# A change to a kernel

A Trainium2 kernel in Tile for eight cores. Each change is traced through the code before it is run; then its result is given, and at the end why.

## The inputs

From the reference program:

~~~python
kernel_name = 'mk_prb_d1_jaxref_r4_b561d4'
_drawn_inputs = setup_float32
def setup_float32(seed: int=0):
    np.random.seed(seed)
    _w = jnp.asarray
    def _L0_attn_setup():
        import jax, jax.numpy as jnp
        import numpy as np
        D_MODEL = 512
        NUM_HEADS = 16
        DK = D_MODEL // NUM_HEADS
        key = jax.random.key(0)
        kx, kq, kk, kv, ko = jax.random.split(key, 5)
        s = 1.0 / np.sqrt(D_MODEL)
        return {'x': jax.random.normal(kx, (4, 512, D_MODEL), dtype=jnp.float32), 'Wq': jax.random.normal(kq, (D_MODEL, D_MODEL), dtype=jnp.float32) * s, 'Wk': jax.random.normal(kk, (D_MODEL, D_MODEL), dtype=jnp.float32) * s, 'Wv': jax.random.normal(kv, (D_MODEL, D_MODEL), dtype=jnp.float32) * s, 'Wo': jax.random.normal(ko, (D_MODEL, D_MODEL), dtype=jnp.float32) * s}
    _L0_attn_in = _L0_attn_setup()
    def _L0_ffn_setup():
        import jax, jax.numpy as jnp
        import numpy as np
        B, S, H, I = (1, 64, 512, 1536)
        def _quantized_matmul(x, w, scale):
            wq = w.astype(jnp.float8_e4m3fn).astype(x.dtype)
            y = jnp.einsum('bsi,io->bso', x, wq)
            return y * scale
        key = jax.random.key(0)
        ks = jax.random.split(key, 7)
        return {'x': jax.random.normal(ks[0], (B, S, H), dtype=jnp.float32), 'gate_w': jax.random.normal(ks[1], (H, I), dtype=jnp.float32) * 0.02, 'up_w': jax.random.normal(ks[2], (H, I), dtype=jnp.float32) * 0.02, 'down_w': jax.random.normal(ks[3], (I, H), dtype=jnp.float32) * 0.02, 'gate_scale': jax.random.uniform(ks[4], (I,), dtype=jnp.float32, minval=0.5, maxval=1.5), 'up_scale': jax.random.uniform(ks[5], (I,), dtype=jnp.float32, minval=0.5, maxval=1.5), 'down_scale': jax.random.uniform(ks[6], (H,), dtype=jnp.float32, minval=0.5, maxval=1.5)}
    _L0_ffn_in = _L0_ffn_setup()
    _d = {'L0_attn_x': _L0_attn_in['x'], 'L0_attn_Wq': _L0_attn_in['Wq'], 'L0_attn_Wk': _L0_attn_in['Wk'], 'L0_attn_Wv': _L0_attn_in['Wv'], 'L0_attn_Wo': _L0_attn_in['Wo'], 'L0_ffn_gate_w': _L0_ffn_in['gate_w'], 'L0_ffn_up_w': _L0_ffn_in['up_w'], 'L0_ffn_down_w': _L0_ffn_in['down_w'], 'L0_ffn_gate_scale': _L0_ffn_in['gate_scale'], 'L0_ffn_up_scale': _L0_ffn_in['up_scale'], 'L0_ffn_down_scale': _L0_ffn_in['down_scale']}
    _x0 = _d['L0_attn_x']
    _d['L0_attn_x'] = jax.random.normal(jax.random.fold_in(jax.random.key(0), 1), (4, 1024, 512), dtype=_x0.dtype)
    del _x0
    return _d
def setup_float32(seed=0):
    import zlib
    import numpy as np
    out = dict(_drawn_inputs(seed))
    spreads = {}
    factors = {}
    for name, (base, spread) in spreads.items():
        noise = np.random.default_rng([zlib.crc32(name.encode()), seed]).standard_normal(out[name].shape)
        drawn = base * np.exp(spread * noise) if base else spread * noise
        out[name] = jnp.asarray(drawn.astype(out[name].dtype))
    for name, factor in factors.items():
        out[name] = (out[name] * factor).astype(out[name].dtype)
    return out
def setup_inputs():
    return {k: jnp.asarray(v).astype(jnp.bfloat16) for k, v in setup_float32(0).items()}
~~~

## The kernel

This version passes the check below.

~~~python
import contextlib
from concourse import mybir
import concourse.bass as bass
from concourse.masks import make_identity
from concourse.libnrt import PhysicalAddress, get_dma_mask_from_physical, logical_to_physical_core_id
BF = mybir.dt.bfloat16
F32 = mybir.dt.float32
I16 = mybir.dt.int16
I32 = mybir.dt.int32
AX = mybir.AxisListType
ALU = mybir.AluOpType
ACT = mybir.ActivationFunctionType
GROUPS = [list(range(8))]
def input_shard_spec():
    return {
        "L0_attn_x": (("core_a", "core_b"), None, None),
        "L0_attn_Wq": ("hbm", None),
        "L0_attn_Wk": ("hbm", None),
        "L0_attn_Wv": ("hbm", None),
        "L0_ffn_gate_w": (("core_a", "core_b"), "hbm"),
        "L0_ffn_up_w": (("core_a", "core_b"), "hbm"),
        "L0_ffn_down_w": (("core_a", "core_b"), "hbm"),
        "L0_ffn_gate_scale": ("hbm",),
        "L0_ffn_up_scale": ("hbm",),
        "L0_ffn_down_scale": ("hbm",),
    }
ROUNDS = {
    0: [[(0, 0, 0, 512)], [(1, 128, 0, 384), (3, 384, 384, 128)], [(2, 256, 0, 256)]],
    1: [[(0, 0, 0, 512)], [(1, 0, 0, 512)], [(2, 0, 0, 512)], [(3, 0, 0, 512)], [(4, 0, 0, 512)],
        [(5, 128, 0, 384), (7, 384, 384, 128)], [(6, 256, 0, 256)]],
}
def phys_of(arm, r):
    return logical_to_physical_core_id(arm.logical - arm.logical % 8 + r, arm.node_id_4, trn_type="TRN2")
def route(arm, src, dst):
    return get_dma_mask_from_physical(phys_of(arm, src), phys_of(arm, dst))
def ones_in(mask):
    return bin(mask).count("1")
def kernel(tc, ins, outs):
    with tc.manual_schedule(engines=None):
        kernel_body(tc, ins, outs)
def kernel_body(tc, ins, outs):
    nc = tc.nc
    x = ins["L0_attn_x"]
    out = outs[0]
    with contextlib.ExitStack() as st:
        sb = st.enter_context(tc.tile_pool(name="sb", bufs=1))
        work = st.enter_context(tc.tile_pool(name="work", bufs=3))
        ppool = st.enter_context(tc.tile_pool(name="pp", bufs=10))
        ps = st.enter_context(tc.tile_pool(name="ps", bufs=4, space=bass.MemoryType.PSUM))
        pss = st.enter_context(tc.tile_pool(name="pss", bufs=1, space=bass.MemoryType.PSUM))
        early_st = contextlib.ExitStack()
        early = early_st.enter_context(tc.tile_pool(name="early", bufs=1))
        x_sb = sb.tile([128, 8, 512], BF, name="x_sb")
        wnat = {n: early.tile([128, 2, 512], BF, name=n + "n") for n in ("Wq", "Wk", "Wv")}
        def loadx(eng, t, n):
            eng.dma_start(out=x_sb[:, t:t + n, :],
                          in_=x[0, 128 * t:128 * (t + n), :].rearrange("(t p) d -> p t d", p=128))
        def loadw(eng, n):
            eng.dma_start(out=wnat[n][:], in_=ins["L0_attn_" + n][:, :].rearrange("(t p) d -> p t d", p=128))
        loadx(nc.sync, 0, 1)
        loadx(nc.scalar, 1, 1)
        loadx(nc.sync, 2, 1)
        loadx(nc.scalar, 3, 1)
        loadw(nc.sync, "Wq")
        loadw(nc.scalar, "Wk")
        gl = early.tile([128, 768], BF, name="gl")
        ul = early.tile([128, 768], BF, name="ul")
        dl = early.tile([128, 3, 256], BF, name="dl")
        gsb = early.tile([128, 768], BF, name="gsb")
        usb = early.tile([128, 768], BF, name="usb")
        dsb = early.tile([128, 256], BF, name="dsb")
        won = early.tile([128, 4, 2, 256], BF, name="won")
        wo_v = ins["L0_attn_Wo"][:, :].rearrange("(t p) d -> p t d", p=128)
        loadx(nc.sync, 4, 2)
        loadx(nc.scalar, 6, 2)
        nc.sync.dma_start(out=gl[:], in_=ins["L0_ffn_gate_w"][:, :])
        nc.sync.dma_start(out=gsb[:], in_=ins["L0_ffn_gate_scale"][:].partition_broadcast(128))
        nc.sync.dma_start(out=ul[:], in_=ins["L0_ffn_up_w"][:, :])
        loadw(nc.sync, "Wv")
        nc.sync.dma_start(out=usb[:], in_=ins["L0_ffn_up_scale"][:].partition_broadcast(128))
        nc.sync.dma_start(out=dl[:], in_=ins["L0_ffn_down_w"][:, :].rearrange("(a p) d -> p a d", p=128))
        nc.sync.dma_start(out=dsb[:], in_=ins["L0_ffn_down_scale"][:].partition_broadcast(128))
        ident = sb.tile([128, 128], BF, name="ident")
        make_identity(nc, ident[:])
        mhalf = sb.tile([128, 1], F32, name="mhalf")
        nc.gpsimd.memset(mhalf[:], -0.5)
        warm = sb.tile([128, 1], F32, name="warm")
        nc.scalar.activation(out=warm[:], in_=mhalf[:], func=ACT.Exp)
        V = sb.tile([128, 8, 8, 33], BF, name="V")
        nc.gpsimd.memset(V[:, :, :, 32:33], 1.0)
        pid = nc.partition_id()
        h = pid % 2
        nc.sync.dma_start(out=won[:, :, 0, :], in_=wo_v[:, :, bass.ds(h * 256, 256)])
        nc.sync.dma_start(out=won[:, :, 1, :], in_=wo_v[:, :, bass.ds((1 - h) * 256, 256)])
        gq = sb.tile([128, 768], BF, name="gq")
        uq = sb.tile([128, 768], BF, name="uq")
        dq = sb.tile([128, 3, 256], BF, name="dq")
        gw = sb.tile([128, 8, 768], BF, name="gw")
        uw = sb.tile([128, 8, 768], BF, name="uw")
        dw = sb.tile([128, 8, 768], BF, name="dw")
        snd = [sb.tile([128, 256], BF, name=f"snd{j}") for j in range(4)]
        rcv = [sb.tile([128, 256], BF, name=f"rcv{j}") for j in range(4)]
        osb = [sb.tile([128, 512], BF, name=f"osb{j}") for j in range(4)]
        og = [sb.tile([128, 7, 512], BF, name=f"og{j}") for j in range(4)]
        shared = [t[:] for t in (gw, uw, dw, *rcv, *og)]
        cc = st.enter_context(tc.collective(replica_groups=GROUPS, shared_outs=shared, sems=12))
        def bcast(dst, src, k):
            cc.remote_dma_broadcast_einops(dst, src, remote_sem=cc.sems[k], repeat="R p f -> S p R f")
            cc.wait_inc(cc.sems[k], 16, acquire=[dst])
        def send(arm, dst_ap, src_ap, k, dst):
            me = arm.logical % 8
            pa = PhysicalAddress.from_phys(phys_of(arm, dst))
            cc.remote_dma(dst_ap, src_ap, remote_sem=cc.sems[k], pid=pa.pnc, routing_id=pa.rid,
                          dma_engine_mask=route(arm, me, dst))
        def evac(dst, src, eng):
            if eng == "v":
                nc.vector.tensor_copy(dst, src)
            else:
                nc.scalar.copy(dst, src)
        wT = {n: sb.tile([128, 4, 256], BF, name=n + "T") for n in wnat}
        WoT = sb.tile([128, 4, 512], BF, name="WoT")
        def transpose4(dst, src, eng):
            p = ps.tile([128, 4, 128], BF, name="tp", tag="ps")
            for k in range(4):
                nc.tensor.transpose(p[:, k, :], src[:, 128 * k:128 * k + 128], ident[:])
            evac(dst, p[:], eng)
        def transpose_w(n, o, eng):
            transpose4(wT[n][:, :, 128 * o:128 * o + 128], wnat[n][:, o, :], eng)
        def transpose_wo(o, eng):
            transpose4(WoT[:, :, 128 * o:128 * o + 128], won[:, o].rearrange("p s c -> p (s c)"), eng)
        xnT = sb.tile([128, 4, 1024], BF, name="xnT")
        xown = sb.tile([128, 4, 4, 128], BF, name="xown")
        mvs, rss, xns = {}, {}, {}
        s6s, ves = {}, {}
        def ln_stats(t):
            s6s[t] = work.tile([128, 6], F32, name="s6")
            nc.vector.bn_stats(s6s[t][:], x_sb[:, t, :])
        def ln_aggr(t):
            mvs[t] = work.tile([128, 2], F32, name="mv", bufs=4)
            nc.vector.bn_aggr(mvs[t][:], s6s[t][:])
        def ln_rstd(t):
            ve = work.tile([128, 1], F32, name="ve")
            nc.vector.tensor_scalar(ve[:], mvs[t][:, 1:2], 1e-5, None, op0=ALU.add)
            rss[t] = work.tile([128, 1], F32, name="rs", bufs=4)
            nc.gpsimd.tensor_tensor(rss[t][:], ve[:], mhalf[:], op=ALU.pow)
        def ln_norm(t):
            xns[t] = early.tile([128, 512], BF, name="xn", bufs=6)
            nc.vector.tensor_scalar(xns[t][:], x_sb[:, t, :], mvs[t][:, 0:1], rss[t][:], op0=ALU.subtract, op1=ALU.mult)
        def ln_t(t, eng):
            transpose4(xnT[:, :, 128 * t:128 * t + 128], xns[t][:], eng)
        QTT = sb.tile([128, 2048], BF, name="QTT")
        KTT = sb.tile([128, 2048], BF, name="KTT")
        QT = [QTT[:, 0:1024], QTT[:, 1024:2048]]
        KT = [KTT[:, 0:1024], KTT[:, 1024:2048]]
        def qk(n, dst, g, lo, w, eng):
            p = ps.tile([128, 512], F32, name="mm", tag="ps")
            for k in range(4):
                nc.tensor.matmul(p[:, 0:w], lhsT=wT[n][:, k, 128 * g:128 * g + 128], rhs=xnT[:, k, lo:lo + w],
                                 start=(k == 0), stop=(k == 3))
            evac(dst[g][:, lo:lo + w], p[:, 0:w], eng)
        def vproj(t, eng):
            p = ps.tile([128, 256], F32, name="mmv", tag="ps")
            for k in range(4):
                nc.tensor.matmul(p[:], lhsT=xnT[:, k, 128 * t:128 * t + 128], rhs=wT["Wv"][:, k, :],
                                 start=(k == 0), stop=(k == 3))
            evac(V[:, t, :, 0:32], p[:].rearrange("p (h d) -> p h d", h=8), eng)
        MAGIC = float(1.5 * 2.0 ** 20)
        qtmp = {}
        def quant_a(src, nm):
            e = early.tile([128, 768], I16, name="qe")
            nc.vector.tensor_scalar(e[:], src.bitcast(I16), 0x7F80, None, op0=ALU.bitwise_and)
            qtmp[nm] = e2 = early.tile([128, 768], BF, name="qe2", bufs=2)
            nc.vector.tensor_scalar(e2[:], e[:].bitcast(BF), 2.0 ** -6, MAGIC, op0=ALU.max, op1=ALU.mult)
        def quant_b(src, nm, eng):
            t = early.tile([128, 768], F32, name="qt")
            eng.tensor_tensor(t[:], src, qtmp[nm][:], op=ALU.add)
            qtmp[nm, "r"] = r = early.tile([128, 768], BF, name="qr")
            eng.tensor_tensor(r[:], t[:], qtmp[nm][:], op=ALU.subtract)
        def quant_c(dst, scale, nm):
            r = qtmp[nm, "r"]
            rv = r[:].rearrange("p (a c) -> p a c", a=3) if nm == "d" else r[:]
            nc.vector.tensor_tensor(dst, rv, scale, op=ALU.mult)
        Pt = {}
        def score_round(g, c, ri):
            rnd = ROUNDS[c][ri]
            s = pss.tile([128, 4, 512], F32, name="sc")
            for (kt, qo, po, w) in rnd:
                for hh in range(4):
                    r = slice(32 * hh, 32 * hh + 32)
                    nc.tensor.matmul(s[:, hh, po:po + w], lhsT=KT[g][r, 128 * kt:128 * kt + 128],
                                     rhs=QT[g][r, 512 * c + qo:512 * c + qo + w], start=True, stop=True)
            wt = sum(z[3] for z in rnd)
            pt = ppool.tile([128, 4, 512], BF, name="pt")
            nc.scalar.activation(out=pt[:, :, 0:wt], in_=s[:, :, 0:wt], func=ACT.Exp, scale=float(32 ** -0.5))
            for (kt, qo, po, w) in rnd:
                if kt >= 4 * c:
                    nc.gpsimd.affine_select(out=pt[:, :, po:po + 128], in_=pt[:, :, po:po + 128],
                                            pattern=[[0, 4], [1, 128]], compare_op=ALU.is_ge, fill=0.0,
                                            base=0, channel_multiplier=-1)
                Pt[g, c, kt] = (pt, po - qo)
        RC = sb.tile([128, 2, 8, 4, 1], F32, name="RC")
        an = sb.tile([128, 8, 2, 4, 32], BF, name="an")
        anf = an[:].rearrange("p t g h d -> p (t g h) d")
        def av(g, t0):
            c = t0 // 4
            p = ps.tile([128, 2, 4, 33], F32, name="av", tag="ps")
            for b in range(2):
                t = t0 + b
                for hh in range(4):
                    for kt in range(t + 1):
                        pt, d = Pt[g, c, kt]
                        q0 = 128 * (t - 4 * c) + d
                        nc.tensor.matmul(p[:, b, hh, :], lhsT=pt[:, hh, q0:q0 + 128], rhs=V[:, kt, 4 * g + hh, :],
                                         start=(kt == 0), stop=(kt == t))
            rc = RC[:, g, t0:t0 + 2]
            nc.vector.reciprocal(rc, p[:, :, :, 32:33])
            nc.vector.tensor_tensor(an[:, t0:t0 + 2, g], p[:, :, :, 0:32], rc.to_broadcast([128, 2, 4, 32]), op=ALU.mult)
        onec = sb.tile([128, 1], BF, name="onec")
        nc.gpsimd.memset(onec[:], 1.0)
        N_SUMS = 128 * 64
        def check_sums():
            rc = RC[:].rearrange("p g t h o -> p (g t h o)")
            lo = work.tile([128, 64], F32, name="lo")
            nc.vector.tensor_scalar(lo[:], rc, 1e-30, None, op0=ALU.is_ge)
            ok = work.tile([128, 64], BF, name="ok")
            nc.vector.scalar_tensor_tensor(ok[:], rc, 1e20, lo[:], op0=ALU.is_le, op1=ALU.mult)
            return ok
        def count_sums(ok):
            p = ps.tile([1, 64], F32, name="cnt", tag="ps")
            nc.tensor.matmul(p[:], lhsT=onec[:], rhs=ok[:], start=True, stop=True)
            cnt = work.tile([1, 1], I32, name="cnti")
            with nc.allow_low_precision("a count below 2**14"):
                nc.vector.tensor_reduce(cnt[:], p[:], axis=AX.X, op=ALU.add)
            return cnt
        def attention_true_max():
            sc = float(32 ** -0.5)
            ki = ppool.tile([128, 1024], I32, name="ki", tag="pt")
            nc.gpsimd.iota(ki[:], pattern=[[1, 1024]], base=0, channel_multiplier=-1)
            kp = ppool.tile([128, 1024], F32, name="kp", tag="pt")
            nc.vector.tensor_copy(kp[:], ki[:])
            with tc.For_i(0, 2, 1, hint_engines=()) as g:
                first = work.tile([128, 1], F32, name="first")
                nc.vector.memset(first[:], 0.0)
                with tc.For_i(0, 8, 1, hint_engines=()) as t:
                    pen = ppool.tile([128, 1024], F32, name="pen", tag="pt")
                    nc.vector.tensor_scalar(pen[:], kp[:], first[:], -3.0e38, op0=ALU.is_gt, op1=ALU.mult)
                    nc.vector.tensor_scalar(first[:], first[:], 128.0, None, op0=ALU.add)
                    for hh in range(4):
                        r = slice(32 * hh, 32 * hh + 32)
                        s = pss.tile([128, 2, 512], F32, name="sc")
                        sp = s[:].rearrange("p a b -> p (a b)")
                        qkh = ppool.tile([32, 1152], BF, name="qkh", tag="pt")
                        nc.vector.tensor_copy(qkh[:, 0:128], QTT[r, bass.ds(g * 1024 + t * 128, 128)])
                        nc.vector.tensor_copy(qkh[:, 128:1152], KTT[r, bass.ds(g * 1024, 1024)])
                        for c in range(2):
                            nc.tensor.matmul(s[:, c, :], lhsT=qkh[:, 0:128], rhs=qkh[:, 128 + 512 * c:640 + 512 * c],
                                             start=True, stop=True)
                        sf = ppool.tile([128, 1024], F32, name="sf", tag="pt")
                        nc.vector.tensor_tensor(sf[:], sp, pen[:], op=ALU.add)
                        nb = work.tile([128, 1], F32, name="nb")
                        nc.vector.tensor_reduce(nb[:], sf[:], axis=AX.X, op=ALU.max)
                        nc.vector.tensor_scalar(nb[:], nb[:], -sc, None, op0=ALU.mult)
                        pr = ppool.tile([128, 1024], BF, name="pr", tag="pt")
                        nc.scalar.activation(out=pr[:], in_=sf[:], func=ACT.Exp, scale=sc, bias=nb[:])
                        tp = ps.tile([128, 8, 128], BF, name="tpp", tag="ps")
                        for kt in range(8):
                            nc.tensor.transpose(tp[:, kt, :], pr[:, 128 * kt:128 * kt + 128], ident[:])
                        prT = ppool.tile([128, 8, 128], BF, name="prT", tag="pt")
                        nc.vector.tensor_copy(prT[:], tp[:])
                        pa = ps.tile([128, 33], F32, name="pa", tag="ps")
                        for kt in range(8):
                            nc.tensor.matmul(pa[:].unsqueeze(1), lhsT=prT[:, kt, :], rhs=V[:, kt, bass.ds(g * 4 + hh, 1), :],
                                             start=(kt == 0), stop=(kt == 7))
                        rc = work.tile([128, 1], F32, name="rc1")
                        nc.vector.reciprocal(rc[:], pa[:, 32:33])
                        nc.vector.tensor_scalar(anf[:, bass.ds(t * 8 + g * 4 + hh, 1), :], pa[:, 0:32].unsqueeze(1), rc[:], None,
                                                op0=ALU.mult)
        keep = {}
        def exchange(j):
            p = ps.tile([128, 2, 2, 128], BF, name="tpa", tag="ps")
            for b in range(2):
                for g in range(2):
                    nc.tensor.transpose(p[:, b, g, :], an[:, 2 * j + b, g].rearrange("p h d -> p (h d)"), ident[:])
            pv = p[:].rearrange("p b g q -> p b (g q)")
            keep[j] = late.tile([128, 256], BF, name=f"keep{j}")
            nc.vector.tensor_copy(snd[j][:].unsqueeze(1), pv[:, bass.ds(1 - h, 1), :])
            nc.vector.tensor_copy(keep[j][:].unsqueeze(1), pv[:, bass.ds(h, 1), :])
        def exchange_send(js):
            for arm in tc.SwitchCoreId([mybir.EngineType.Pool], n=256):
                me = arm.logical % 8
                for j in js:
                    send(arm, rcv[j][:], snd[j][:], 3 + j, me ^ 1)
                for j in js:
                    cc.wait_inc(cc.sems[3 + j], ones_in(route(arm, me ^ 1, me)), acquire=[rcv[j][:]])
        gwv = gw[:].rearrange("p (k s) c -> p k s c", k=4)
        uwv = uw[:].rearrange("p (k s) c -> p k s c", k=4)
        dwv = dw[:].rearrange("p (r s) (a c) -> p r a s c", r=4, a=3)
        xo = xown[:].rearrange("p k j t -> p k (j t)")
        hT = []
        pgs = {}
        def take_own(k):
            nc.vector.tensor_copy(xown[:, k].unsqueeze(2),
                                  xnT[:, k, :].rearrange("p (j s t) -> p j s t", j=4, s=2)[:, :, bass.ds(h, 1), :])
        def ffn_gate(m):
            hf, cc0 = m // 6, (m % 6) * 128
            pgs[m] = pg = ps.tile([128, 512], F32, name="mmg", tag="ps")
            for k in range(4):
                nc.tensor.matmul(pg[:], lhsT=gwv[:, k, hf, cc0:cc0 + 128], rhs=xo[:, k, :], start=(k == 0), stop=(k == 3))
            th = work.tile([128, 512], F32, name="th", bufs=2)
            nc.scalar.activation(out=th[:], in_=pg[:], func=ACT.Tanh, scale=0.5)
            sg = pgs[m] = work.tile([128, 512], F32, name="sg", bufs=2)
            nc.vector.scalar_tensor_tensor(sg[:], th[:], 1.0, pg[:], op0=ALU.add, op1=ALU.mult)
        def ffn_up(m):
            hf, cc0 = m // 6, (m % 6) * 128
            pu = ps.tile([128, 512], F32, name="mmu", tag="ps")
            for k in range(4):
                nc.tensor.matmul(pu[:], lhsT=uwv[:, k, hf, cc0:cc0 + 128], rhs=xo[:, k, :], start=(k == 0), stop=(k == 3))
            nc.vector.scalar_tensor_tensor(hT[m][:], pgs[m][:], 0.5, pu[:], op0=ALU.mult, op1=ALU.mult)
        def final(j, lo, w):
            p = ps.tile([128, 512], F32, name="mmo", tag="ps")
            pv = p[:, 0:w] if w < 512 else p[:].rearrange("p (s c) -> p s c", s=2)
            for m in range(12):
                rhs = dwv[:, m // 3, m % 3, lo // 256, :] if w < 512 else dwv[:, m // 3, m % 3, :, :]
                nc.tensor.matmul(pv, lhsT=hT[m][:, 128 * j:128 * j + 128], rhs=rhs, start=(m == 0), stop=False)
            for k in range(4):
                src = keep[j] if k < 2 else rcv[j]
                nc.tensor.matmul(p[:, 0:w], lhsT=src[:, 128 * (k % 2):128 * (k % 2) + 128], rhs=WoT[:, k, lo:lo + w],
                                 start=False, stop=(k == 3))
            nc.vector.tensor_tensor(osb[j][:, lo:lo + w].unsqueeze(1), p[:, 0:w].unsqueeze(1),
                                    x_sb[:, bass.ds(2 * j + h, 1), lo:lo + w], op=ALU.add)
        def out_send(j, lo, w, k):
            ov = out[:, 256 * j:256 * j + 256, lo:lo + w].rearrange("b (s p) d -> p b s d", p=128)
            hi = lo + w
            for arm in tc.SwitchCoreId([mybir.EngineType.Pool, mybir.EngineType.SP, mybir.EngineType.Activation], n=256):
                me = arm.logical % 8
                if me:
                    send(arm, og[j][:, me - 1, lo:hi], osb[j][:, lo:hi], k, 0)
                else:
                    cc.wait_entry_barrier(synchronizes=[])
                    cc.wait_inc(cc.sems[k], sum(ones_in(route(arm, r, 0)) for r in range(1, 8)), acquire=[og[j][:, :, lo:hi]])
                    nc.sync.dma_start(out=out[0, 256 * j:256 * j + 128, lo:hi], in_=osb[j][:, lo:hi])
                    nc.sync.dma_start(out=ov[:, 1:4, 0, :], in_=og[j][:, 1:7:2, lo:hi])
                    nc.scalar.dma_start(out=ov[:, :, 1, :], in_=og[j][:, 0:7:2, lo:hi])
        warm_ps = pss.tile([128, 4, 512], F32, name="sc")
        wv_ = warm_ps[:].rearrange("p a b -> p (a b)").bitcast(BF)
        def spin(n):
            for i in range(n):
                nc.tensor.transpose(wv_[:, 128 * (i % 8):128 * (i % 8) + 128], ident[:], ident[:])
        spin(32)
        ln_stats(0)
        ln_stats(1)
        ln_aggr(0)
        ln_stats(2)
        ln_rstd(0)
        ln_aggr(1)
        ln_rstd(1)
        ln_stats(3)
        ln_norm(0)
        ln_aggr(2)
        ln_norm(1)
        ln_rstd(2)
        ln_aggr(3)
        ln_rstd(3)
        ln_norm(2)
        ln_norm(3)
        ln_stats(4)
        ln_stats(5)
        ln_aggr(4)
        ln_stats(6)
        ln_rstd(4)
        ln_aggr(5)
        ln_rstd(5)
        transpose_w("Wq", 0, "s")
        spin(8)
        transpose_w("Wk", 0, "s")
        spin(4)
        ln_t(0, "s")
        spin(4)
        ln_t(1, "s")
        spin(6)
        transpose_w("Wq", 1, "s")
        transpose_w("Wk", 1, "s")
        qk("Wq", QT, 0, 0, 256, "s")
        ln_t(2, "s")
        qk("Wk", KT, 0, 0, 256, "s")
        ln_t(3, "s")
        qk("Wq", QT, 0, 256, 256, "s")
        qk("Wk", KT, 0, 256, 256, "s")
        ln_norm(4)
        ln_aggr(6)
        ln_stats(7)
        ln_rstd(6)
        ln_norm(5)
        ln_aggr(7)
        ln_rstd(7)
        ln_norm(6)
        quant_a(gl[:], "g")
        ln_norm(7)
        NPS, NP = 4, 10
        SEM = 0.12
        clk = {"pe": 10.0, "s": 10.0, "v": 12.6, "p": 12.0}
        slots = [0.0] * NPS
        slot_i = [0]
        psl = [0.0] * NP
        done = {("q", 0, 0): 10.5, ("k", 0, 0): 10.5, ("n", 4): 10.3, ("n", 5): 11.0, ("n", 6): 11.6, ("n", 7): 12.6, "ga": 12.3}
        INF = 1e9
        def dep(needs):
            return max([0.0] + [done.get(n, INF) for n in needs])
        class U:
            def __init__(self, name, fn, pe, ev, needs=(), after=0.0):
                self.name, self.fn, self.pe, self.ev, self.needs, self.after = name, fn, pe, ev, needs, after
            def start(self):
                return max(clk["pe"], dep(self.needs), slots[slot_i[0] % NPS], self.after)
            def emit(self):
                s0 = self.start()
                end = clk["pe"] = s0 + self.pe
                eng = min(self.ev, key=lambda e: max(clk[e], end + SEM) + self.ev[e])
                self.fn(eng)
                fin = clk[eng] = max(clk[eng], end + SEM) + self.ev[eng]
                slots[slot_i[0] % NPS] = fin + SEM
                slot_i[0] += 1
                done[self.name] = fin + SEM
        class Gate(U):
            def emit(self):
                s0 = self.start()
                end = clk["pe"] = s0 + self.pe
                self.fn("s")
                clk["s"] = max(clk["s"], end + SEM) + 0.48
                fin = clk["v"] = max(clk["v"], clk["s"] + SEM) + 0.6
                slots[slot_i[0] % NPS] = fin + SEM
                slot_i[0] += 1
                done[self.name] = end
                done[self.name + ("sg",)] = fin
        class Round:
            def __init__(self, g, c, r, i):
                self.g, self.c, self.r, self.i = g, c, r, i
                self.w = sum(z[3] for z in ROUNDS[c][r]) / 512
            def start(self):
                return max(clk["pe"], dep([("q", self.g, self.c), ("k", self.g, self.c)]), done.get("sc", 0.0), psl[self.i % NP])
            def emit(self):
                s0 = self.start()
                end = clk["pe"] = s0 + 0.2 + 0.27 * self.w
                score_round(self.g, self.c, self.r)
                fin = clk["s"] = max(clk["s"], end + SEM) + 0.13 + 1.63 * self.w
                done["sc"] = fin + SEM
                psl[self.i % NP] = INF
                for z in ROUNDS[self.c][self.r]:
                    if z[0] >= 4 * self.c:
                        fin = clk["p"] = max(clk["p"], fin + SEM) + 0.58
                    done["p", self.g, self.c, z[0]] = fin + SEM
                pslot[self.g, self.c].append(self.i % NP)
        pslot = {(g, c): [] for g in range(2) for c in range(2)}
        class AV(U):
            def emit(self):
                U.emit(self)
                _, g, t0 = self.name
                if t0 % 4 == 2:
                    for i in pslot[g, t0 // 4]:
                        psl[i] = clk["pe"] + SEM
        class B:
            def __init__(self, name, fn, eng, cost, needs=(), delay=0.0):
                self.name, self.fn, self.eng, self.cost, self.needs, self.delay = name, fn, eng, cost, needs, delay
            def start(self):
                return max(clk[self.eng], dep(self.needs))
            def emit(self):
                fin = clk[self.eng] = self.start() + self.cost
                self.fn()
                done[self.name] = fin + SEM + self.delay
        V512, V512F = {"v": 0.33, "s": 0.48}, {"v": 0.6, "s": 0.48}
        rounds = [Round(g, c, r, 0) for c in range(2) for g in range(2) for r in range(len(ROUNDS[c]))]
        for i, r in enumerate(rounds):
            r.i = i
        qu = lambda n, dst, g, c: U((n[1], g, c), lambda e: qk(n, dst, g, 512 * c, 512, e), 1.05, V512F,
                                    [("x", t) for t in range(4 * c, 4 * c + 4)])
        for t in range(4):
            done["x", t] = 9.0
        lnt = lambda t: U(("x", t), lambda e: ln_t(t, e), 0.27, V512, [("n", t)])
        vp = lambda t: U(("v", t), lambda e: vproj(t, e), 0.54, {"v": 0.33, "s": 0.32}, ["wv0", "wv1", ("x", t)])
        avu = lambda g, t0: AV(("av", g, t0), lambda e: av(g, t0), 0.1 * (2 * t0 + 3) + 0.1, {"v": 0.65},
                               [("p", g, t0 // 4, kt) for kt in range(t0 + 2)] + [("v", kt) for kt in range(t0 + 2)])
        units = [qu("Wq", QT, 1, 0), qu("Wk", KT, 1, 0)]
        units += [lnt(t) for t in range(4, 8)]
        units += [U(f"wv{o}", lambda e, o=o: transpose_w("Wv", o, e), 0.27, V512, after=11.0) for o in range(2)]
        units += [qu("Wq", QT, 0, 1), qu("Wk", KT, 0, 1)]
        units += [vp(t) for t in range(4)]
        units += [qu("Wq", QT, 1, 1), qu("Wk", KT, 1, 1)]
        units += [avu(g, t0) for g in range(2) for t0 in (0, 2)]
        units += [vp(t) for t in range(4, 8)]
        units += [U(("wo", o), lambda e, o=o: transpose_wo(o, e), 0.27, V512, after=16.0) for o in range(4)]
        units += [avu(g, t0) for g in range(2) for t0 in (4, 6)]
        for m in range(12):
            units.append(Gate(("fg", m), lambda e, m=m: ffn_gate(m), 1.05, None, ["gw", "late", "xo"]))
            units.append(U(("fu", m), lambda e, m=m: ffn_up(m), 1.05, {"v": 0.6}, ["uw", ("fg", m), ("fg", m)]))
        dlf = dl[:].rearrange("p a c -> p (a c)")
        dqf = dq[:].rearrange("p a c -> p (a c)")
        dscale = dsb[:].unsqueeze(1).to_broadcast([128, 3, 256])
        bg = [B("gb", lambda: quant_b(gl[:], "g", nc.gpsimd), "p", 3.4, ["ga"]),
              B("ua", lambda: quant_a(ul[:], "u"), "v", 0.7),
              B("gc", lambda: (quant_c(gq[:], gsb[:], "g"), bcast(gw[:], gq[:], 0)), "v", 0.47, ["gb"]),
              B("ub", lambda: quant_b(ul[:], "u", nc.gpsimd), "p", 3.4, ["ua", "gc"]),
              B("uc", lambda: (quant_c(uq[:], usb[:], "u"), bcast(uw[:], uq[:], 1)), "v", 0.47, ["ub"]),
               B("xo", lambda: [take_own(k) for k in range(4)], "v", 0.8, [("x", t) for t in range(4, 8)]),
               B("da", lambda: quant_a(dlf, "d"), "v", 0.7, ["xo", "uc"]),
               B("db", lambda: quant_b(dlf, "d", nc.vector), "v", 1.9, ["da"]),
               B("dc", lambda: (quant_c(dq[:], dscale, "d"), bcast(dw[:], dqf, 2)), "v", 0.47, ["db"])]
        def open_late():
            nonlocal late
            early_st.close()
            late = st.enter_context(tc.tile_pool(name="late", bufs=1, reuse_waits="tile"))
            hT.extend(late.tile([128, 512], BF, name=f"hT{m}") for m in range(12))
        late = None
        bg.append(B("late", open_late, "p", 0.0, ["dc"] + [("wo", o) for o in range(4)]))
        bgs = [[b for b in bg if b.eng == "v"], [b for b in bg if b.eng == "p"]]
        def attention_left():
            return rounds or any(u.name[0] == "av" for u in units)
        def tail_steps():
            ok = check_sums()
            yield
            yield
            cnt = count_sums(ok)
            slot_i[0] += 1
            yield
            yield
            n_ok = nc.values_load(cnt[:], min_val=0, max_val=N_SUMS)
            with tc.If(n_ok < N_SUMS):
                attention_true_max()
            for j in range(4):
                exchange(j)
            exchange_send([0, 1, 2, 3])
            yield
        steps = tail_steps()
        while rounds or units or any(bgs):
            if not attention_left():
                next(steps, None)
            if "gc" in done and "gw" not in done:
                done["gw"] = done["gc"] + 6.0
            if "uc" in done and "uw" not in done:
                done["uw"] = max(done["uc"] + 6.0, done["gw"] + 4.5)
            pick = None
            if rounds and rounds[0].start() <= clk["pe"] + 0.3:
                pick = rounds[0]
            else:
                cands = [u for u in units if u.start() < INF] + rounds[:1]
                cands = [u for u in cands if u.start() < INF]
                soon = [u for u in cands if u.start() <= clk["pe"] + 0.05]
                pick = soon[0] if soon else min(cands, key=lambda u: u.start(), default=None)
            t_pick = pick.start() if pick else INF
            ready = [b for b in bgs if b and b[0].start() < INF and b[0].start() <= t_pick + 0.8]
            if ready:
                ready[0].pop(0).emit()
                continue
            assert pick is not None
            (units if pick in units else rounds).remove(pick)
            pick.emit()
        for _ in steps:
            pass
        for j, lo, w, k in [(0, 0, 512, 7), (1, 0, 512, 8), (2, 0, 512, 9), (3, 0, 256, 10), (3, 256, 256, 11)]:
            final(j, lo, w)
            out_send(j, lo, w, k)
~~~

## The check

Each version is built for the chip and then run in the instruction-level simulator with its race detector on. The run must end, and the outputs must be finite and agree with the reference within bounds. A version can fail by a data race, a semaphore race, a deadlock, NaN or inf, wrong values, a read of memory that it has not written, or a refusal by the build. The simulator fills memory that was never written with NaN and refuses most reads of bytes that still belong to an earlier tile. Tile gives a tile its slot at its first write; tiles of one tag take their slots in the order in which the code first writes them, while other ready work may be reordered; a deadlock over slots is found when the kernel is built. The race detector takes semaphore waits and drains, with what follows from them, as order. Queue order serves between TensorE's matmuls and transposes, except in the row-tile case below; on another engine it does not order a compute instruction's write after an earlier compute instruction's read, whatever the distance. It also counts as data races, when nothing orders them, two engines on one PSUM bank and 32-partition quadrant, reads included; two matmuls from different row tiles of one tiling mode into one bank and quadrant; and two Pool instructions in which different Q7 cores both read or both write the same 16 partitions, the cores being counted from each operand's start partition. A wait on an engine's compute instruction covers its earlier compute instructions. Most reads of SBUF or PSUM bytes last written under another tensor's name are refused, padding included.

## Change 1, to the kernel above

~~~diff
--- before.py
+++ after.py
@@ -48,6 +48,7 @@
         ppool = st.enter_context(tc.tile_pool(name="pp", bufs=10))
         ps = st.enter_context(tc.tile_pool(name="ps", bufs=4, space=bass.MemoryType.PSUM))
         pss = st.enter_context(tc.tile_pool(name="pss", bufs=1, space=bass.MemoryType.PSUM))
+        qpool = st.enter_context(tc.tile_pool(name="qpool", bufs=1))
         early_st = contextlib.ExitStack()
         early = early_st.enter_context(tc.tile_pool(name="early", bufs=1))
         x_sb = sb.tile([128, 8, 512], BF, name="x_sb")
@@ -63,12 +64,13 @@
         loadx(nc.scalar, 3, 1)
         loadw(nc.sync, "Wq")
         loadw(nc.scalar, "Wk")
+        loadw(nc.sync, "Wv")
         gl = early.tile([128, 768], BF, name="gl")
         ul = early.tile([128, 768], BF, name="ul")
-        dl = early.tile([128, 3, 256], BF, name="dl")
+        dl = qpool.tile([128, 3, 256], BF, name="dl")
         gsb = early.tile([128, 768], BF, name="gsb")
         usb = early.tile([128, 768], BF, name="usb")
-        dsb = early.tile([128, 256], BF, name="dsb")
+        dsb = qpool.tile([128, 256], BF, name="dsb")
         won = early.tile([128, 4, 2, 256], BF, name="won")
         wo_v = ins["L0_attn_Wo"][:, :].rearrange("(t p) d -> p t d", p=128)
         loadx(nc.sync, 4, 2)
@@ -76,7 +78,6 @@
         nc.sync.dma_start(out=gl[:], in_=ins["L0_ffn_gate_w"][:, :])
         nc.sync.dma_start(out=gsb[:], in_=ins["L0_ffn_gate_scale"][:].partition_broadcast(128))
         nc.sync.dma_start(out=ul[:], in_=ins["L0_ffn_up_w"][:, :])
-        loadw(nc.sync, "Wv")
         nc.sync.dma_start(out=usb[:], in_=ins["L0_ffn_up_scale"][:].partition_broadcast(128))
         nc.sync.dma_start(out=dl[:], in_=ins["L0_ffn_down_w"][:, :].rearrange("(a p) d -> p a d", p=128))
         nc.sync.dma_start(out=dsb[:], in_=ins["L0_ffn_down_scale"][:].partition_broadcast(128))
@@ -103,7 +104,7 @@
         osb = [sb.tile([128, 512], BF, name=f"osb{j}") for j in range(4)]
         og = [sb.tile([128, 7, 512], BF, name=f"og{j}") for j in range(4)]
         shared = [t[:] for t in (gw, uw, dw, *rcv, *og)]
-        cc = st.enter_context(tc.collective(replica_groups=GROUPS, shared_outs=shared, sems=12))
+        cc = st.enter_context(tc.collective(replica_groups=GROUPS, shared_outs=shared, sems=15))
         def bcast(dst, src, k):
             cc.remote_dma_broadcast_einops(dst, src, remote_sem=cc.sems[k], repeat="R p f -> S p R f")
             cc.wait_inc(cc.sems[k], 16, acquire=[dst])
@@ -167,14 +168,14 @@
         MAGIC = float(1.5 * 2.0 ** 20)
         qtmp = {}
         def quant_a(src, nm):
-            e = early.tile([128, 768], I16, name="qe")
+            e = qpool.tile([128, 768], I16, name="qe")
             nc.vector.tensor_scalar(e[:], src.bitcast(I16), 0x7F80, None, op0=ALU.bitwise_and)
-            qtmp[nm] = e2 = early.tile([128, 768], BF, name="qe2", bufs=2)
+            qtmp[nm] = e2 = qpool.tile([128, 768], BF, name="qe2", bufs=2)
             nc.vector.tensor_scalar(e2[:], e[:].bitcast(BF), 2.0 ** -6, MAGIC, op0=ALU.max, op1=ALU.mult)
         def quant_b(src, nm, eng):
-            t = early.tile([128, 768], F32, name="qt")
+            t = qpool.tile([128, 768], F32, name="qt")
             eng.tensor_tensor(t[:], src, qtmp[nm][:], op=ALU.add)
-            qtmp[nm, "r"] = r = early.tile([128, 768], BF, name="qr")
+            qtmp[nm, "r"] = r = qpool.tile([128, 768], BF, name="qr")
             eng.tensor_tensor(r[:], t[:], qtmp[nm][:], op=ALU.subtract)
         def quant_c(dst, scale, nm):
             r = qtmp[nm, "r"]
@@ -310,17 +311,20 @@
             nc.scalar.activation(out=th[:], in_=pg[:], func=ACT.Tanh, scale=0.5)
             sg = pgs[m] = work.tile([128, 512], F32, name="sg", bufs=2)
             nc.vector.scalar_tensor_tensor(sg[:], th[:], 1.0, pg[:], op0=ALU.add, op1=ALU.mult)
-        def ffn_up(m):
+        held = []
+        def ffn_up(m, hold=False):
             hf, cc0 = m // 6, (m % 6) * 128
             pu = ps.tile([128, 512], F32, name="mmu", tag="ps")
             for k in range(4):
                 nc.tensor.matmul(pu[:], lhsT=uwv[:, k, hf, cc0:cc0 + 128], rhs=xo[:, k, :], start=(k == 0), stop=(k == 3))
-            nc.vector.scalar_tensor_tensor(hT[m][:], pgs[m][:], 0.5, pu[:], op0=ALU.mult, op1=ALU.mult)
+            def rest():
+                nc.vector.scalar_tensor_tensor(hT[m][:], pgs[m][:], 0.5, pu[:], op0=ALU.mult, op1=ALU.mult)
+            held.append(rest) if hold else rest()
         def final(j, lo, w):
             p = ps.tile([128, 512], F32, name="mmo", tag="ps")
             pv = p[:, 0:w] if w < 512 else p[:].rearrange("p (s c) -> p s c", s=2)
             for m in range(12):
-                rhs = dwv[:, m // 3, m % 3, lo // 256, :] if w < 512 else dwv[:, m // 3, m % 3, :, :]
+                rhs = dwv[:, m // 3, m % 3, lo // 256, lo % 256:lo % 256 + w] if w < 512 else dwv[:, m // 3, m % 3, :, :]
                 nc.tensor.matmul(pv, lhsT=hT[m][:, 128 * j:128 * j + 128], rhs=rhs, start=(m == 0), stop=False)
             for k in range(4):
                 src = keep[j] if k < 2 else rcv[j]
@@ -377,15 +381,16 @@
         ln_t(0, "s")
         spin(4)
         ln_t(1, "s")
-        spin(6)
-        transpose_w("Wq", 1, "s")
-        transpose_w("Wk", 1, "s")
+        spin(12)
         qk("Wq", QT, 0, 0, 256, "s")
         ln_t(2, "s")
         qk("Wk", KT, 0, 0, 256, "s")
         ln_t(3, "s")
+        spin(6)
         qk("Wq", QT, 0, 256, 256, "s")
         qk("Wk", KT, 0, 256, 256, "s")
+        transpose_w("Wq", 1, "s")
+        transpose_w("Wk", 1, "s")
         ln_norm(4)
         ln_aggr(6)
         ln_stats(7)
@@ -490,7 +495,7 @@
         units += [avu(g, t0) for g in range(2) for t0 in (4, 6)]
         for m in range(12):
             units.append(Gate(("fg", m), lambda e, m=m: ffn_gate(m), 1.05, None, ["gw", "late", "xo"]))
-            units.append(U(("fu", m), lambda e, m=m: ffn_up(m), 1.05, {"v": 0.6}, ["uw", ("fg", m), ("fg", m)]))
+            units.append(U(("fu", m), lambda e, m=m: ffn_up(m, hold[0]), 1.05, {"v": 0.6}, ["uw", ("fg", m), ("fg", m)]))
         dlf = dl[:].rearrange("p a c -> p (a c)")
         dqf = dq[:].rearrange("p a c -> p (a c)")
         dscale = dsb[:].unsqueeze(1).to_broadcast([128, 3, 256])
@@ -500,7 +505,7 @@
               B("ub", lambda: quant_b(ul[:], "u", nc.gpsimd), "p", 3.4, ["ua", "gc"]),
               B("uc", lambda: (quant_c(uq[:], usb[:], "u"), bcast(uw[:], uq[:], 1)), "v", 0.47, ["ub"]),
                B("xo", lambda: [take_own(k) for k in range(4)], "v", 0.8, [("x", t) for t in range(4, 8)]),
-               B("da", lambda: quant_a(dlf, "d"), "v", 0.7, ["xo", "uc"]),
+               B("da", lambda: quant_a(dlf, "d"), "v", 0.7, ["xo", "uc", ("fu", 3)]),
                B("db", lambda: quant_b(dlf, "d", nc.vector), "v", 1.9, ["da"]),
                B("dc", lambda: (quant_c(dq[:], dscale, "d"), bcast(dw[:], dqf, 2)), "v", 0.47, ["db"])]
         def open_late():
@@ -509,10 +514,11 @@
             late = st.enter_context(tc.tile_pool(name="late", bufs=1, reuse_waits="tile"))
             hT.extend(late.tile([128, 512], BF, name=f"hT{m}") for m in range(12))
         late = None
-        bg.append(B("late", open_late, "p", 0.0, ["dc"] + [("wo", o) for o in range(4)]))
+        bg.append(B("late", open_late, "p", 0.0, ["xo", "uc", "wv0", "wv1"] + [("wo", o) for o in range(4)]))
         bgs = [[b for b in bg if b.eng == "v"], [b for b in bg if b.eng == "p"]]
         def attention_left():
             return rounds or any(u.name[0] == "av" for u in units)
+        hold = [False]
         def tail_steps():
             ok = check_sums()
             yield
@@ -520,13 +526,17 @@
             cnt = count_sums(ok)
             slot_i[0] += 1
             yield
+            hold[0] = True
             yield
+            hold[0] = False
             n_ok = nc.values_load(cnt[:], min_val=0, max_val=N_SUMS)
             with tc.If(n_ok < N_SUMS):
                 attention_true_max()
             for j in range(4):
                 exchange(j)
             exchange_send([0, 1, 2, 3])
+            for fn in held:
+                fn()
             yield
         steps = tail_steps()
         while rounds or units or any(bgs):
@@ -554,6 +564,7 @@
             pick.emit()
         for _ in steps:
             pass
-        for j, lo, w, k in [(0, 0, 512, 7), (1, 0, 512, 8), (2, 0, 512, 9), (3, 0, 256, 10), (3, 256, 256, 11)]:
+        for k, (j, lo, w) in enumerate([(0, 0, 512), (1, 0, 256), (1, 256, 256), (2, 0, 256), (2, 256, 256), (3, 0, 256),
+                                        (3, 256, 128), (3, 384, 128)], 7):
             final(j, lo, w)
             out_send(j, lo, w, k)
~~~

### Trace

1. The hunks in order.
 - New SBUF pool `qpool`, bufs=1, opened before `early`.
 - `loadw(nc.sync, "Wv")` moves up the sync queue.
 - `dl`, `dsb` and the `qe`, `qe2`, `qt`, `qr` tags go from `early` to `qpool`.
 - Collective semaphores go from 12 to 15.
 - `ffn_up` gets `hold`, which defers the VectorE read of `pu` (tag `ps`, 4 slots).
 - `final` slices `dwv` by `lo % 256`.
 - The second transposes of Wq and Wk move below four `qk` calls, and the spin counts change.
 - `da` now needs `("fu", 3)`; `late` needs `xo`, `uc`, `wv0`, `wv1` and the four `wo`, no longer `dc`.
 - `tail_steps` sets `hold` for one trip and runs `held` after the sends.
 - The output goes in eight pieces on k = 7..14.

2. Space. Before, `early` held 3×2048 (wnat) + 4×1536 (gl, ul, gsb, usb) + 4096 (won) + 6×1024 (xn) = 22528 bytes, plus 1536 + 512 + 1536 + 3072 + 3072 + 1536 = 11264 for the moved tiles. The sum is still 33792. `late` needs 12×1024 + 4×512 = 14336, which fits over the 22528 that `early` gives back. The peak does not grow.

3. Does a read from `early` remain after `early_st.close()`? `late` waits for emission of its needs. `gl` is read by gb, and gb precedes gc, ub and uc. `ul` and `usb` are read in ub and uc. `wnat["Wv"]` is read in wv0 and wv1, which are now listed. Wq and Wk are transposed in the prelude. `won` is read in wo 0..3. `xns[4..7]` are read by `ln_t`, and `xo` needs x 4..7. The remaining d-quantisation allocates from `qpool`, which stays open. Every reader is therefore emitted first, and the `late` tiles wait on tile reuse. `hT[m]` is written by `rest()` before `final` reads it, and `keep[j]` is written in `exchange`.

4. Is there a cycle in the planner? da → fu 3 → fg 3 → late → uc, xo, wv, wo. None of these needs da or dc. The v list runs ua, gc, uc, xo, da, db, dc, so uc and xo come before da; the p list runs gb, ub, late. The loop ends only when `any(bgs)` is false, so dc and its broadcast of `dw` come before `final`.

5. qpool rings. `qe` (1 slot) goes g, u, d, each read by the next VectorE instruction. `qe2` (2 slots) lets d take g's slot, last read in gb. `qt` and `qr` (1 slot) go gb, ub, db; the readers of r are gc, uc and dc. ub needs gc, and da needs uc. All readers precede the next writer in the code.

6. `sg` has bufs=2. Opening `late` earlier raises a question: can three gates be emitted before `fu 0`, so that sg 2 waits on a reader that comes later on VectorE? By the plan, round 0 puts p near 13.6, gb ends near 17, gc near 17.6, so gw is about 23.7; ub ends near 22.7, uc near 23.3, so uw is about 29.4. `late` needs `wo`. Ahead of it in the list stand six qk (6.3), four lnt (1.1), wv (0.5), eight vproj (4.3) and four early av (2.4), about 14.6 of PE time. Rounds take roughly a fifth of the PE, so wo is reached near 28 and `late` near 29 to 30. Then `fu 0` is startable at nearly the same time as `fg 0`, and list order takes fu 0 before a third gate. Two gates ahead would still fit. This is an estimate with a margin of a couple of microseconds.

7. Prelude. `qk(..., 0, ...)` reads `wT[n][:, k, 0:128]`, written by `transpose_w(n, 0)`. The half 128:256 is written after, before the g = 1 units. `wnat["Wv"]` exists when the moved load is issued. `spin` writes 8×128 bf16 = 2048 bytes, bank 0 of `warm_ps`, all from TensorE, and every spin precedes the first `score_round`, which takes the one `sc` slot after it.

8. Hold. The trips of `next(steps)` are: 1 check, 2 nothing, 3 count, 4 `hold[0] = True`, 5 `hold[0] = False` and the tail. Only one emission falls between 4 and 5, so at most one `pu` is held. If it is a gate or a background step, nothing is held.

9. If a `fu` is held, its `pu` occupies one of four `ps` slots through `attention_true_max` (8 tiles in the body) and `exchange` (4 tiles), with its reader after them. Does a fifth tile have to take that slot? Tile allocates slots from a free pool, so three stay usable; `tpp` and `pa` are evacuated within their own head, and each `tpa` is read twice by VectorE at once. Only a strict rotation over four would close a cycle here, and the printed code does not show one: the `slot_i % NPS` model is the kernel's own estimate. sg of the held unit also stays live, but no gate is emitted before `fn()` runs.

10. `rest` closes over `m`, `pu` and the `hT` list as parameters or locals, and `pgs[m]` is still that unit's sg. Both operands are legal: one PSUM input and one SBUF input, output in SBUF. The Trainium skill's PSUM page allows VectorE one tensor input from PSUM. `held` runs before `final` reads hT. Where fewer units remain, `for _ in steps` drives the rest.

11. `final` slices. (1, 256, 256) gives s = 1, columns 0:256; (3, 384, 128) gives s = 1, columns 128:256; (3, 256, 128) gives s = 1, 0:128. `WoT[:, k, lo:lo + w]` and `x_sb` match. w = 512 keeps the old path. Each output is within one 2 KiB bank.

12. Semaphores. Eight pieces take k = 7..14, and 15 allocated gives indices 0..14. Each k is used once; 0..2 are broadcasts and 3..6 exchanges. Each wait sums the seven routes. The `og` and `osb` column ranges are disjoint, so later pieces do not overwrite bytes in flight. All cores issue the dw broadcast and the exchange in the same order, so moving it makes no cross-core cycle.

13. Weighing. No certain fault was found. The riskiest places are the held `pu` slot, closed by free-pool allocation, and the sg ring, closed by wo and uw arriving together. The more likely failure would be a slot deadlock at build. The forecast is that the version should pass.

Verdict before the run: it passes the check (chance of passing: 75 in 100).

### Result

The version deadlocked.

~~~text
concourse.bass_interp.DeadlockException: Deadlock detected!
Tile tpp_1338 (needed by I-1301, BassTileConditionalBlock from kernel.py::533) is waiting for a slot of tag 'ps' of pool 'ps' (bufs=4); only 1 of that tag's slots is held (by mmu_1282), but this control-flow block can't start until as many are free as its body uses.
If the tiles on a line above must be live at the same time, raise bufs= for their tag or give some of them another tag.
Core 0, ins I-1470, InstMatmult from kernel.py::284 deadlocked waiting for instruction I-1432, InstTensorScalarPtr from kernel.py::277 to complete in instruction I-1470
Core 0, ins I-1470, InstMatmult from kernel.py::284 deadlocked waiting for instruction I-1396, InstTensorScalarPtr from kernel.py::277 to complete in instruction I-1470
Core 0, ins I-1470, InstMatmult from kernel.py::284 deadlocked waiting for instruction I-1458, InstMatmult from kernel.py::273 to start in instruction I-1470
Core 0, ins I-1470, InstMatmult from kernel.py::284 deadlocked waiting for instruction I-1301, BassTileConditionalBlock from kernel.py::533 to start in instruction I-1470
Core 0, ins I-1471, InstMatmult from kernels/tile_own_cdb738a
~~~

## Trying a fix

The block built from `with tc.If(n_ok < N_SUMS):` cannot start: `tpp_1338` wants tag `ps` (bufs=4), while `mmu_1282` holds one slot. Each of the four heads in `attention_true_max` makes a `tpp` and a `pa`, eight `ps` tiles, so the block likely asks for all four slots. A unit emitted between `hold[0] = True` and `hold[0] = False` leaves its `pu` unread until `for fn in held:`, which follows the block: a cycle. The hold set this off; step 9 counted slots per tile, not per block. The cut I-1470 lines likely show only followers. The body must leave `ps` alone. PSUM is full at 4 + 4 banks, but `s`, `tp` and `pa` of a head live one after another, so tag `sc` can serve all three. Moving `held` ahead of the block would lose the deferral.

~~~diff
--- before.py
+++ after.py
@@ -264,10 +264,10 @@
                         pr = ppool.tile([128, 1024], BF, name="pr", tag="pt")
                         nc.scalar.activation(out=pr[:], in_=sf[:], func=ACT.Exp, scale=sc, bias=nb[:])
-                        tp = ps.tile([128, 8, 128], BF, name="tpp", tag="ps")
+                        tp = pss.tile([128, 8, 128], BF, name="tpp", tag="sc")
                         for kt in range(8):
                             nc.tensor.transpose(tp[:, kt, :], pr[:, 128 * kt:128 * kt + 128], ident[:])
                         prT = ppool.tile([128, 8, 128], BF, name="prT", tag="pt")
                         nc.vector.tensor_copy(prT[:], tp[:])
-                        pa = ps.tile([128, 33], F32, name="pa", tag="ps")
+                        pa = pss.tile([128, 33], F32, name="pa", tag="sc")
                         for kt in range(8):
                             nc.tensor.matmul(pa[:].unsqueeze(1), lhsT=prT[:, kt, :], rhs=V[:, kt, bass.ds(g * 4 + hh, 1), :],
~~~

The block then uses no `ps` slot, so a held `mmu` can outlive it, and `exchange` has three free slots for tiles that are read at once. In a head, `s` is read into `sf` before `tp` is written, and `tp` into `prT` before `pa`, so one `sc` slot suffices. Both tiles fit its 8 KiB and PSUM stays at eight banks. The remaining risk is a fault after the block, in the earlier opening of `late` or the eight pieces, that the deadlock hid. Chance of passing: 82 in 100.

The patched version passed the check.

The run confirms that the block builds and the whole check passes with `tpp` and `pa` on tag `sc`; the patched version was not run on a chip. The patch cures the fault and keeps the hold. In the fallback the next `s` now waits for `pa` to be read. Nothing printed shows whether the run took the If, so the pass bears out that the block can be placed, not the values that the fallback computes. "The body must leave `ps` alone" is too strong: by the message, a body that needs at most three slots would also do.

## Why change 1 failed

The rule that decides the case comes from the message: the block "can't start until as many are free as its body uses". One slot held leaves three, so the body's demand must be all four, and the only reader that would free the held slot is ordered behind the block. In the first kernel the same body was protected because `ffn_up` read `pu` at once, before the If.

On a chip. The build stops while the instructions are being ordered, so no program exists and nothing reaches a chip.

The trace in hindsight. Step 9 went wrong. It found the right `pu`, tag, reader and block, then closed with "three stay usable" and "Only a strict rotation over four would close a cycle here". That assumes the body's tiles take slots one by one as they are written. A Tile If is scheduled as one discrete unit, not interleaved with outside instructions, so the slot demand had to be asked about the block as a whole. The printed code shows the risk; the exact rule is stated by the message.

Step 13 repeated this error when it called the place closed by free-pool allocation, and its forecast of a pass was false. The space sums of step 2 (22528, 11264 and 14336 bytes), the five trips of step 8 and the semaphores 7 to 14 of step 12 hold. The patched version keeps all of these as they were.

To carry over. When a change defers a tile's last reader past a `tc.If` or another control-flow block, check whether the body uses that tile's tag, and whether the slots left free are as many as the body uses. The block here needed all four slots free before it could start, so one slot released only after it was a deadlock.
